# Renumbering of the spare node windows: dummy slots, the padding-step column, and the sizes of hT, aggT and products[1]

A Trainium2 kernel in raw Bass, reviewed for correctness before it was run.

## The reference

~~~python
import numpy as np
import jax
import jax.numpy as jnp
def _softmax(x, axis=-1):
    return jax.nn.softmax(x, axis=axis)
def _gelu(x):
    return jax.nn.gelu(x, approximate=True)
def _silu(x):
    return jax.nn.silu(x)
def _sigmoid(x):
    return jax.nn.sigmoid(x)
def _layernorm(x, axis=-1, eps=1e-05):
    m = jnp.mean(x, axis=axis, keepdims=True)
    v = jnp.var(x, axis=axis, keepdims=True)
    return (x - m) / jnp.sqrt(v + eps)
def _scatter_add(tgt, idx, src, axis=0):
    return tgt.at[idx].add(src)
def _segment_sum(src, seg, n):
    return jax.ops.segment_sum(src, seg, n)
kernel_name = 'mk_gnn_resnorm_d1_gnn_r8_859a8e'
def setup_inputs(seed: int=0):
    np.random.seed(seed)
    _w = jnp.asarray
    def _rec_inputs():
        import jax
        import jax.numpy as jnp
        _gk = jax.random.key(seed)
        x = -0.0003713 + 1 * jax.random.normal(jax.random.fold_in(_gk, 1), (12500, 128), jnp.float32)
        src = jax.random.randint(jax.random.fold_in(_gk, 2), (200000,), 0, 12500, jnp.int32)
        dst = jax.random.randint(jax.random.fold_in(_gk, 3), (200000,), 0, 12500, jnp.int32)
        _o = jnp.argsort(dst, stable=True)
        src = src[_o]
        dst = dst[_o]
        edge_type_8 = jax.random.randint(jax.random.fold_in(_gk, 12), (200000,), 0, 8, jnp.int32)
        return (x, src, dst, edge_type_8)
    x, src, dst, edge_type_8 = _rec_inputs()
    def _L0_gnn_setup():
        import jax, jax.numpy as jnp
        import numpy as np
        N_NODES = 12500
        N_EDGES = 200000
        HIDDEN = 128
        N_REL = 8
        N_BASES = 8
        N_LAYERS = 2
        def _rgcn_conv(x, src, dst, et, basis, comp, root, bias):
            W = jnp.einsum('rb,bio->rio', comp, basis)
            xw = jnp.einsum('ni,rio->nro', x, W)
            msgs = xw[src, et]
            seg = dst * N_REL + et
            summed = jax.ops.segment_sum(msgs, seg, num_segments=N_NODES * N_REL)
            cnt = jax.ops.segment_sum(jnp.ones((msgs.shape[0],), x.dtype), seg, num_segments=N_NODES * N_REL)
            mean = summed / jnp.maximum(cnt, 1.0)[:, None]
            agg = mean.reshape(N_NODES, N_REL, HIDDEN).sum(axis=1)
            return agg + x @ root + bias
        key = jax.random.key(seed)
        ks = jax.random.split(key, 8)
        x = jax.random.normal(ks[0], (N_NODES, HIDDEN), dtype=jnp.float32)
        edge_index = jax.random.randint(ks[1], (2, N_EDGES), 0, N_NODES, dtype=jnp.int64)
        edge_type = jax.random.randint(ks[2], (N_EDGES,), 0, N_REL, dtype=jnp.int64)
        s = 1.0 / np.sqrt(HIDDEN)
        basis = jax.random.normal(ks[3], (N_LAYERS, N_BASES, HIDDEN, HIDDEN), dtype=jnp.float32) * s
        comp = jax.random.normal(ks[4], (N_LAYERS, N_REL, N_BASES), dtype=jnp.float32) * (1.0 / np.sqrt(N_BASES))
        root = jax.random.normal(ks[5], (N_LAYERS, HIDDEN, HIDDEN), dtype=jnp.float32) * s
        bias = jnp.zeros((N_LAYERS, HIDDEN), dtype=jnp.float32)
        return {'x': x, 'edge_index': edge_index, 'edge_type': edge_type, 'basis': basis, 'comp': comp, 'root': root, 'bias': bias}
    _L0_gnn_all = _L0_gnn_setup()
    _L0_gnn_in = {k: v for k, v in _L0_gnn_all.items() if k in ('basis', 'comp', 'root', 'bias')}
    del _L0_gnn_all
    return {'x': x, 'src': src, 'dst': dst, 'edge_type_8': edge_type_8, 'L0_gnn_basis': _L0_gnn_in['basis'], 'L0_gnn_comp': _L0_gnn_in['comp'], 'L0_gnn_root': _L0_gnn_in['root'], 'L0_gnn_bias': _L0_gnn_in['bias']}
def reference(x, src, dst, edge_type_8, L0_gnn_basis, L0_gnn_comp, L0_gnn_root, L0_gnn_bias):
    import jax
    import jax.numpy as jnp
    def _L0_gnn_ref(x, edge_index, edge_type, basis, comp, root, bias):
        import jax, jax.numpy as jnp
        import numpy as np
        N_NODES = 12500
        N_EDGES = 200000
        HIDDEN = 128
        N_REL = 8
        N_BASES = 8
        N_LAYERS = 2
        def _rgcn_conv(x, src, dst, et, basis, comp, root, bias):
            W = jnp.einsum('rb,bio->rio', comp, basis)
            xw = jnp.einsum('ni,rio->nro', x, W)
            msgs = xw[src, et]
            seg = dst * N_REL + et
            summed = jax.ops.segment_sum(msgs, seg, num_segments=N_NODES * N_REL)
            cnt = jax.ops.segment_sum(jnp.ones((msgs.shape[0],), x.dtype), seg, num_segments=N_NODES * N_REL)
            mean = summed / jnp.maximum(cnt, 1.0)[:, None]
            agg = mean.reshape(N_NODES, N_REL, HIDDEN).sum(axis=1)
            return agg + x @ root + bias
        src, dst = (edge_index[0], edge_index[1])
        h = x
        for l in range(N_LAYERS):
            h_new = _rgcn_conv(h, src, dst, edge_type, basis[l], comp[l], root[l], bias[l])
            h_new = jax.nn.relu(h_new)
            h = h_new + h
        return h
    edge_index = jnp.stack([src, dst])
    x = _layernorm(x + _L0_gnn_ref(x, edge_index, edge_type_8, L0_gnn_basis, L0_gnn_comp, L0_gnn_root, L0_gnn_bias), axis=-1)
    return x
_drawn_inputs = setup_inputs
def setup_inputs(seed=0):
    import zlib
    import numpy as np
    out = dict(_drawn_inputs(seed))
    spreads = {'L0_gnn_bias': (0.0, 0.1)}
    factors = {}
    for name, (base, spread) in spreads.items():
        noise = np.random.default_rng([zlib.crc32(name.encode()), seed]).standard_normal(out[name].shape)
        drawn = base * np.exp(spread * noise) if base else spread * noise
        out[name] = jnp.asarray(drawn.astype(out[name].dtype))
    for name, factor in factors.items():
        out[name] = (out[name] * factor).astype(out[name].dtype)
    return out
~~~

## The kernel before

This version passed the check below.

Parts that the change does not touch are left out, as marked.

~~~python
import numpy as np
import concourse.bass as bass
from concourse import mybir
from concourse.alu_op_type import AluOpType as ALU
from contextlib import ExitStack
F32 = mybir.dt.float32
I32 = mybir.dt.int32
BF16 = mybir.dt.bfloat16
ACT = mybir.ActivationFunctionType
P = 128
EPS = 1e-5
COUNT_BITS = 4095
TRUE_BY_SCHEDULE = "the schedule on the chip takes them from counts of tiles and windows, bounded by the shapes"
def build(nc, x, srcT, src_tail, etT, et_tail, dst_ends, dst, et, basis, comp, root, bias, out):
    N, H = x.shape
    E = dst.shape[0]
    LAYERS, RELS, BASES = comp.shape
    R = 128
    TILES = -(-E // R)
    FULL = E // R
    TAIL = E - FULL * R
    assert TAIL
    WIN = P
    WINDOWS = -(-N // WIN)
    BATCH = 8
    BATCHES = -(-(TILES + WINDOWS - 1) // BATCH)
    GROUPS = -(-BATCHES * BATCH // P)
    RING = 100
    HALF = RING // 2
    FLIGHT = 10
    GROUP = 5
    LAG = RING - FLIGHT
    ROUNDS = TILES // RING
    REST = TILES - ROUNDS * RING
    assert REST and ROUNDS >= 4 and HALF % FLIGHT == 0
    ROWS = 125
    COLS = E // ROWS
    assert ROWS * COLS == E
    TROWS = -(-TILES // P)
    TLAST = TILES - (TROWS - 1) * P
    CH = 512
    CHUNKS = -(-N // CH)
    SPAN = 2
    assert SPAN * P >= P + WINDOWS
    BIG = 100000.0
    assert max(TILES, GROUPS * P) <= COUNT_BITS
    NODE_TILES = -(-N // P)
    STAGES = 6
    UNROLL = 6
    SLOT_BUFS = 3
    SPARSE = 192
    DENSE = 2
    assert SPARSE % UNROLL == 0 and UNROLL // 2 == SLOT_BUFS and SPARSE < BATCHES
    slot_batch = [b for b in range(1, SPARSE, 2)] + [b for b in range(SPARSE, BATCHES) for _ in range(DENSE)]
    IN_LOOP = len(slot_batch)
    DUMMY = WINDOWS + 1
    COMPLETE_AT_LEAST = [min(WINDOWS, max(0, b * BATCH - (TILES - 1))) for b in slot_batch]
    SLOTS = max([WINDOWS] + [i + 1 + WINDOWS - c for i, c in enumerate(COMPLETE_AT_LEAST)])
    assert SLOTS > IN_LOOP and BATCHES * BATCH - (TILES - 1) >= WINDOWS
    NODES = (DUMMY + SLOT_BUFS) * WIN
    def width(c):
        return min(CH, N - c * CH)
    def parts(c):
        return [(k, min(P, width(c) - k)) for k in range(0, width(c), P)]
    def pieces(c):
        whole = width(c) // P * P
        return [q for q in ((0, P, whole), (whole, width(c) - whole, H)) if q[1] and q[2]]
    keys = nc.dram_tensor("keys", (TILES, R), F32).ap()
    counts = nc.dram_tensor("counts", (TILES, R), F32).ap()
    products = [nc.dram_tensor(f"products{n}", ((N, NODES)[n] * RELS, H), F32).ap() for n in range(LAYERS)]
    slot_col = nc.dram_tensor("slot_col", (SLOTS + 1, 1), I32).ap()
    idxT = nc.dram_tensor("idxT", (R, TILES), I32).ap()
    step_tile = nc.dram_tensor("step_tile", (GROUPS * P, 2), I32).ap()
    step_col = nc.dram_tensor("step_col", (GROUPS * P, 1), I32).ap()
    OFF0 = 13
    tile_step = nc.dram_tensor("tile_step", (16 + TROWS * P, 1), I32).ap()
    with ExitStack() as ctx:
        def sb(name, shape, dt=F32):
            return ctx.enter_context(nc.sbuf_tensor(name, shape, dt))
        def sem(name):
            return ctx.enter_context(nc.semaphore(name))
        hT = sb("hT", [P, NODES])
        aggT = sb("aggT", [P, NODES])
        hnew = sb("hnew", [P, SLOT_BUFS, WIN])
        third = sb("third", [P, RELS * H])
        ring = sb("ring", [P, RING * P])
        relnorm = sb("relnorm", [P, 2, GROUPS * P])
        W = sb("W", [P, LAYERS, RELS * H])
        onehot = sb("onehot", [P, 2 * BATCH, P])
        S = sb("S", [P, 2, BATCH * P])
        rows = sb("rows", [P, 2 * BATCH, P])
        idx_rest = sb("idx_rest", [P, REST], I32)
        iota = rows[:, 0:SPAN, :].rearrange("p k c -> p (k c)")
        seg_order = sb("seg_order", [P, P])
        ident = sb("ident", [P, P])
        ones = rows[:, SPAN, :]
        compB = rows[:, SPAN + 1, 0:LAYERS * RELS * BASES]
        part = sb("part", [P, 1])
        step_no = sb("step_no", [P, GROUPS])
        tile_base = sb("tile_base", [P, TROWS])
        rootW = sb("rootW", [P, LAYERS, H])
        biasT = sb("biasT", [P, LAYERS])
        idx = sb("idx", [P, 2, HALF], I32)
        sched_i = sb("sched_i", [TROWS, P], I32)
        before = sb("before", [TROWS, TROWS])
        carry = sb("carry", [TROWS, 1])
        offT = sb("offT", [P, TROWS])
        one_dd = sb("one_dd", [P, TROWS, 3], BF16)
        dd = sb("dd", [P, TROWS])
        found = sb("found", [P, GROUPS, 3])
        tmpg = sb("tmpg", [P, 3, GROUPS])
        win128 = sb("win128", [P, GROUPS])
        idxg = sb("idxg", [P, GROUPS], I32)
        stile = sb("stile", [P, GROUPS, 2], I32)
        scol = sb("scol", [P, GROUPS], I32)
        first_last = sb("first_last", [P, 4])
        ends = rows[:, SPAN + 2, 0:2 * RELS]
        bounds = rows[:, SPAN + 2, 2 * RELS:6 * RELS]
        init = rows[:, SPAN + 2, 6 * RELS:8 * RELS]
        NB = 8
        stats = W[:, 0, 0:NB * 24].rearrange("p (q i k) -> p q i k", q=NB, k=6)
        moments = W[:, 0, NB * 24:NB * 32].rearrange("p (q i k) -> p q i k", q=NB, k=2)
        rstd = W[:, 0, NB * 32:NB * 44].rearrange("p (q k i) -> p q k i", q=NB, k=3)
        epsc = sb("epsc", [P, 1])
        bank = [ctx.enter_context(nc.psum_tensor(f"bank{i}", [P, 512], F32)) for i in range(8)]
        PB = 2
        carry_psum, turned_psum = bank[3][0:TROWS, 256:257], bank[3][:, 264:264 + 2 * TROWS]
        seg_psum = bank[7][:, 0:P]
        a = 0
        def carve(n):
            nonlocal a
            v = aggT[0:ROWS, a:a + n]
            a += n
            return v
        dst_f = carve(COLS + 2)
        et_f = carve(COLS)
        keep = carve(COLS + 1)
        mine = carve(COLS)
        pair_f = aggT[0:ROWS, N - 2 * COLS:N]
        dst_i, et_i = dst_f.bitcast(I32), et_f.bitcast(I32)
        total = dst_f[:, 0:COLS]
        key, count = pair_f[:, 0:COLS], pair_f[:, COLS:2 * COLS]
        tile_nodes = aggT[0:TROWS, a:a + 2 * P].bitcast(I32).rearrange("p (k j) -> p k j", k=2)
        tile_win = aggT[0:TROWS, a + 2 * P:a + 4 * P].rearrange("p (k j) -> p k j", k=2)
        sched = aggT[0:TROWS, a + 4 * P:a + 8 * P].rearrange("p (k j) -> p k j", k=4)
        assert a + 8 * P <= N - 2 * COLS
        spare = relnorm[:, :, :].rearrange("p t s -> p (t s)")
# ... lines 148 to 155 left out
        at += 2 * TILES
        complete_i = ring[0:1, at:at + IN_LOOP].bitcast(I32)
        slots = ring[0:1, at + IN_LOOP:at + IN_LOOP + 5 * SLOTS].rearrange("a (k j) -> a k j", k=5)
        at += IN_LOOP + 5 * SLOTS
# ... lines 160 to 170 left out
        rows_out = x_in
        pair_in = aggT[:, 0:GROUPS * 2 * R].rearrange("p (b t s) -> p b t s", b=GROUPS, t=2)
        assert GROUPS * 2 * R <= N - 2 * COLS
        pad_row = rows[0:1, SPAN + 3:SPAN + 5, 0:R - TAIL]
# ... lines 175 to 213 left out
        layers = [Layer(n) for n in range(LAYERS)]
        def move_rows(eng, dram, sbuf, c, to_dram, done):
            whole = width(c) // P * P
            for lo, n, w in ((0, P, whole), (whole, width(c) - whole, width(c) - whole)):
                if w:
                    d = dram[c * CH + lo:c * CH + lo + w, :].rearrange("(t p) f -> p t f", p=n)
                    s = sbuf[0:n, lo:lo + w // n * H].rearrange("p (t f) -> p t f", f=H)
                    eng.dma_start(*((d, s) if to_dram else (s, d))).then_inc(done, 16)
        def store_rows(eng, dram, sbuf, c, done):
            move_rows(eng, dram, sbuf, c, True, done)
        def moves(c):
            return (width(c) >= P) + (width(c) % P > 0)
        def stores(k, upto=CHUNKS):
            return sum(moves(c) for c in range(k, upto, 4))
        def over_batches(eng, body, slots_of=None):
            for b in range(UNROLL):
                body(b, b, b >= 2)
                if slots_of and b % 2:
                    slots_of(b, b // 2, 1)
            turns = (SPARSE if slots_of else BATCHES) // UNROLL
            with eng.Fori(1, turns) as i:
                for u in range(UNROLL):
                    body(i * UNROLL + u, u, True)
                    if slots_of and u % 2:
                        slots_of(i * UNROLL + u, i * SLOT_BUFS + u // 2, 1, u // 2)
            for b in range(turns * UNROLL, BATCHES):
                body(b, b % UNROLL, True)
                if slots_of:
                    slots_of(b, slot_batch.index(b), DENSE)
        def last_slots(slots_of):
            for j in range(IN_LOOP, SLOTS, BATCH):
                slots_of(BATCHES, j, min(BATCH, SLOTS - j))
        def buffer_of(j, known):
            return j % SLOT_BUFS if isinstance(j, int) else known
        def slot_columns(engine, j, n):
            _, cols = nc.values_load_multi_w_load_instructions(
                slot_col[bass.ds(j, n), :].rearrange("s a -> a s"), engines=[engine],
                min_val=0, max_val=(DUMMY + SLOT_BUFS - 1) * WIN, skip_runtime_bounds_check_because=TRUE_BY_SCHEDULE)
            return cols
        def by_pool(L, c):
# ... lines 254 to 261 left out
        def tile_nodes_of(i):
            return slice(i * P, min(N, i * P + P))
        def stored_count(q):
            return len(range(q, NODE_TILES, STAGES))
        def tiles_of(c):
            return range(c * (CH // P), min(NODE_TILES, (c + 1) * (CH // P)))
        T_BANKS = (4, 5, 6, 7)
        LEAD = 8
        PER_CHUNK = RELS * BASES // LEAD
# ... lines 271 to 283 left out
        def factors(dve, v, c, link):
# ... lines 285 to 288 left out
            v.scalar_tensor_tensor(rstd[:, q, 2, 0:m], moments[:, q, 0:m, 0], -1.0, rstd[:, q, 1, 0:m],
                                   ALU.mult, ALU.mult).then_inc(ln_ready, 1)
        block = ctx.enter_context(nc.Block())
        @block.gpsimd
        def _(pool):
# ... lines 294 to 304 left out
            with nc.allow_non_contiguous_dma(reason="tables by step"):
                g.dma_start(tile_step[OFF0:OFF0 + TROWS * P, :].rearrange("(t j) a -> t (j a)", j=P), sched_i[:]
                            ).then_inc(tables_out, 16)
                g.dma_start(step_tile.rearrange("(g p) c -> p g c", p=P), stile[:]).then_inc(tables_out, 16)
                g.dma_start(step_col.rearrange("(g p) a -> p (g a)", p=P), scol[:]).then_inc(tables_out, 16)
                pool.wait_ge(tables_out, 48)
                g.dma_start(complete_i[:, 0:SPARSE // 2],
                            step_col.rearrange("(b s) a -> a b s", s=2 * BATCH)[:, 0:SPARSE // 2, BATCH]).then_inc(cols_in, 16)
                g.dma_start(complete_i[:, SPARSE // 2:SPARSE // 2 + BATCHES - SPARSE],
                            step_col.rearrange("(b s) a -> a b s", s=BATCH)[:, SPARSE:BATCHES, 0]).then_inc(cols_in, 16)
            pool.wait_ge(pairs_ready, 1)
            for half, (of_tiles, of_edges) in enumerate(((keys, key), (counts, count))):
# ... lines 317 to 320 left out
            for k in range(GROUPS):
                if k >= 2:
                    pool.wait_ge(pair_got[k % 2], 32 * (k // 2))
                for half, of_tiles in enumerate((keys, counts)):
                    g.indirect_dma_start(out=pair_in[:, k, half], out_offset=None, in_=of_tiles,
                                         in_offset=bass.IndirectOffsetOnAxis(ap=idxg[:, k:k + 1], axis=0)
                                         ).then_inc(pair_got[k % 2], 16)
            pool.wait_ge(slots_ready, 1)
            g.dma_start(slot_col.rearrange("(a j) c -> a (j c)", a=1), slot_i).then_inc(slots_out, 16)
            def gather(L, slot, index):
                g.indirect_dma_start(out=ring[0:R, slot * P:(slot + 1) * P], out_offset=None, in_=products[L.n],
                                     in_offset=bass.IndirectOffsetOnAxis(ap=index, axis=0)
                                     ).then_inc(L.got[slot // GROUP % (FLIGHT // GROUP)], 16)
# ... lines 334 to 347 left out
            for L in layers:
# ... lines 349 to 352 left out
                else:
                    pool.wait_ge(layers[0].weighted, BATCHES * BATCH)
                    _, needed = nc.values_load_multi_w_load_instructions(
                        slot_col[SLOTS:SLOTS + 1, :].rearrange("s a -> a s"), engines=[mybir.EngineType.Pool],
                        min_val=1, max_val=SLOTS, skip_runtime_bounds_check_because=TRUE_BY_SCHEDULE)
                    pool.wait_ge(slot_landed, needed[0] & COUNT_BITS)
                    pool.nop(nofuse=True)
# ... lines 360 to 367 left out
            L = layers[1]
            pool.wait_ge(L.added, BATCHES * BATCH)
            mine_c = [c for c in range(CHUNKS) if by_pool(L, c)]
            for i in range(len(mine_c) + 1):
                if i < len(mine_c):
                    w = nodes(mine_c[i])
                    g.tensor_scalar(aggT[:, w], aggT[:, w], 0.0, None, ALU.max).then_inc(L.relu_made, 1)
                if i:
                    w = nodes(mine_c[i - 1])
                    pool.wait_ge(L.relu_made, i)
                    g.tensor_tensor(hT[:, w], hT[:, w], aggT[:, w], ALU.add).then_inc(L.made_pool, 1)
        @block.sync
        def _(sp):
# ... lines 381 to 420 left out
            def pass_on(L, i, n, free, landings):
                if free:
                    _, done = nc.values_load_multi_w_load_instructions(
                        tile_step[bass.ds(i - LAG + OFF0 + 1, FLIGHT), :].rearrange("(k g) a -> a k g", g=GROUP)[:, :, GROUP - 1],
                        engines=[mybir.EngineType.SP], min_val=1, max_val=GROUPS * P,
                        skip_runtime_bounds_check_because=TRUE_BY_SCHEDULE)
                for k in range(0, n, GROUP):
                    of = min(GROUP, n - k)
                    if free:
                        sp.wait_ge(L.weighted, done[k // GROUP] & COUNT_BITS)
                        sp.nop(nofuse=True)
                    sp.wait_ge(L.got[k // GROUP], landings * GROUP - 16 * (GROUP - of))
# ... lines 433 to 443 left out
            for L in layers:
# ... lines 445 to 450 left out
                for i in range(0, REST, FLIGHT):
                    pass_on(L, ROUNDS * RING + i, min(FLIGHT, REST - i), True, 16 * ((ROUNDS * RING + i) // FLIGHT + 1))
                if L.n == 0:
                    load_idx(layers[1], 0, 0)
# ... lines 455 to 461 left out
        def _(act):
# ... lines 463 to 491 left out
            def start_agg(L, c):
                act.wait_ge(L.root_made, c + 1)
                s.activation(aggT[:, c * CH:c * CH + width(c)], bank[c % 2][:, 0:width(c)], ACT.Identity,
                             bias=biasT[:, L.n:L.n + 1]).then_inc(L.agg_ready, 1)
            for c in range(LEAD):
# ... lines 497 to 518 left out
            def weigh_batch(L, b, u, late):
                _, v = nc.values_load_multi_w_load_instructions(
                    step_tile[bass.ds(b * BATCH, BATCH), :].rearrange("(a s) c -> a (s c)", a=1),
                    engines=[mybir.EngineType.Activation], min_val=0, max_val=(RING - 1) * P,
                    skip_runtime_bounds_check_because=TRUE_BY_SCHEDULE)
                for k in range(BATCH):
                    if k % 4 == 0:
# ... lines 526 to 531 left out
            def keep_slots(b, first, n, known=0):
                L = layers[1]
                cols = slot_columns(mybir.EngineType.Activation, first, n)
                for k in range(n):
                    j, q = first + k, buffer_of(first + k, known)
                    if not isinstance(j, int) or j >= SLOT_BUFS:
                        act.wait_ge(L.stored[q], (j - q) // SLOT_BUFS * 16)
                        act.sem_inc(slot_landed, 1)
                    for half in range(2):
# ... lines 541 to 543 left out
                    act.wait_ge(L.root_made, j + 1)
                    s.activation(aggT[:, bass.ds(cols[k], WIN)], bank[6][:, 0:WIN], ACT.Identity,
                                 bias=biasT[:, L.n:L.n + 1]).then_inc(L.agg_ready, 1)
                    act.wait_ge(L.staged, j * 2 + 2)
                    act.dma_start(products[1].rearrange("(n r) f -> n (r f)", r=RELS)[bass.ds(cols[k], WIN), :],
                                  slot_stage[q]).then_inc(L.stored[q], 16)
            act.wait_ge(tables_out, 48)
            act.wait_ge(slots_out, 16)
            over_batches(act, lambda b, u, late: weigh_batch(layers[0], b, u, late), keep_slots)
            last_slots(keep_slots)
            for j in range(SLOTS, SLOTS + SLOT_BUFS):
                act.wait_ge(layers[1].stored[j % SLOT_BUFS], 16 * (j // SLOT_BUFS))
                act.sem_inc(slot_landed, 1)
            over_batches(act, lambda b, u, late: weigh_batch(layers[1], b, u, late))
            act.wait_ge(layers[1].scattered, 2 * BATCHES)
            for c in range(4):
                move_rows(act, x, final_x[:, c], c, False, x_again[c])
# ... lines 561 to 581 left out
        def _(pe):
# ... lines 583 to 635 left out
            def count_masks():
                pe.wait_ge(mask_made, TROWS)
                for k in range(GROUPS):
                    for i in range(min(k + 1, TROWS)):
                        m = mask[:, i, (k - i) * P:(k - i + 1) * P] if k - i < SPAN else ones_bf
                        last = t.matmul(bank[3][:, 3 * k:3 * k + 3], m, one_dd[:, i, :], start=(i == 0),
                                        stop=(i == min(k, TROWS - 1)))
                last.then_inc(mask_used, 1)
            def multiply_first(c):
# ... lines 645 to 670 left out
            L = layers[0]
# ... lines 672 to 694 left out
            def multiply_slots(b, first, n, known=0):
                L = layers[1]
                for k in range(n):
# ... lines 698 to 705 left out
                    if late:
                        pe.wait_ge(L.agg_ready, j)
                    t.matmul(bank[6][:, 0:WIN], rootW[:, 1, :], hnew[:, q], start=True, stop=True).then_inc(L.root_made, 1)
            pe.wait_ge(layers[0].agg_ready, CHUNKS)
            pe.wait_ge(w_kept, 2 * LAYERS)
            pe.wait_ge(table_kept, GROUPS)
            over_batches(pe, lambda b, u, late: scatter(layers[0], b, u), multiply_slots)
            last_slots(multiply_slots)
            pe.wait_ge(layers[0].added, BATCHES * BATCH)
            over_batches(pe, lambda b, u, late: scatter(layers[1], b, u))
            for c in range(CHUNKS):
# ... lines 717 to 726 left out
        def _(dve):
# ... lines 728 to 742 left out
            v.memset(epsc[:], EPS)
            v.memset(aggT[:, N:], 0.0)
            v.memset(hT[:, N:], 0.0)
            v.memset(runT, 0.0)
            dve.wait_ge(iota_done, 1)
            v.tensor_scalar(ident[:], iota[:, 0:P], part[:], None, ALU.is_equal)
            link(v.tensor_scalar(before[:], iota[0:TROWS, 0:TROWS], part[0:TROWS], None, ALU.is_gt))
            dve.sem_inc(const_done, 1)
            dve.wait_ge(turned_in, 64)
            link(v.scalar_tensor_tensor(src_all, src_all, float(RELS), et_all, ALU.mult, ALU.add))
            dve.sem_inc(idx_made, 1)
            dve.wait_ge(edges_in, 64)
            v.tensor_tensor(keep, dst_i[:, 1:COLS + 2], dst_i[:, 0:COLS + 1], ALU.is_equal)
            v.tensor_scalar(first_last[0:ROWS, 0:1], dst_i[:, 1:2], float(RELS), None, ALU.mult)
            v.tensor_scalar(first_last[0:ROWS, 1:2], dst_i[:, COLS:COLS + 1], float(RELS), None, ALU.mult)
            link(v.scalar_tensor_tensor(key, dst_i[:, 1:COLS + 1], float(RELS), et_i, ALU.mult, ALU.add))
            v.tensor_scalar(ends[0:ROWS, 0:RELS], iota[0:ROWS, 0:RELS], first_last[0:ROWS, 0:1], None, ALU.add)
            link(v.tensor_scalar(ends[0:ROWS, RELS:], iota[0:ROWS, 0:RELS], first_last[0:ROWS, 1:2], None, ALU.add))
            for r in range(2 * RELS):
                link(v.tensor_scalar(mine, key, ends[0:ROWS, r:r + 1], 0.0, ALU.is_equal, ALU.add,
                                     accum_out=bounds[0:ROWS, r:r + 1]))
            link(v.tensor_tensor(first_last[0:ROWS, 2:3], first_last[0:ROWS, 0:1], first_last[0:ROWS, 1:2], ALU.is_equal))
            v.tensor_scalar(bounds[0:ROWS, 2 * RELS:3 * RELS], ones[0:ROWS, 0:RELS], first_last[0:ROWS, 2:3], keep[:, 0:1],
                            ALU.mult, ALU.mult)
            link(v.tensor_scalar(bounds[0:ROWS, 3 * RELS:], ones[0:ROWS, 0:RELS], first_last[0:ROWS, 2:3],
                                 keep[:, COLS:COLS + 1], ALU.mult, ALU.mult))
            dve.sem_inc(bounds_to_pe, 1)
            link(v.tensor_copy(key, dst_i[:, 1:COLS + 1]))
            dve.wait_ge(tiles_in, 6 * 16)
            link(v.tensor_scalar(tile_nodes, tile_nodes, WIN.bit_length() - 1, None, ALU.logical_shift_right))
            link(v.tensor_copy(tile_win, tile_nodes))
            link(v.memset(tile_win[0:1, 1, 0:1], -1.0))
            link(v.scalar_tensor_tensor(sched[:, 0, :], tile_win[:, 0, :], -1.0, tile_win[:, 1, :], ALU.add, ALU.subtract))
            link(v.tensor_tensor_scan(sched[:, 1, :], ones[0:TROWS, :], sched[:, 0, :], 0.0, ALU.mult, ALU.add))
            dve.sem_inc(to_pe, 1)
            dve.wait_ge(bounds_from_pe, 1)
            link(v.tensor_copy(boundT[:, :, 0:ROWS], bank[2][0:RELS, :].rearrange("p (k c) -> p k c", k=4)[:, :, 0:ROWS]))
            v.tensor_tensor_scan(runT[:, 2, 0:ROWS], boundT[:, 2, 0:ROWS], boundT[:, 1, 0:ROWS], 0.0, ALU.mult, ALU.add)
            link(v.tensor_tensor_scan(runT[:, 3, 0:ROWS][:, ::-1], boundT[:, 3, 0:ROWS][:, ::-1],
                                      boundT[:, 0, 0:ROWS][:, ::-1], 0.0, ALU.mult, ALU.add))
            v.tensor_copy(runT[:, 0, 1:ROWS], runT[:, 2, 0:ROWS - 1])
            link(v.tensor_tensor(runT[:, 1, 0:ROWS - 1], runT[:, 2, 0:ROWS - 1], runT[:, 3, 1:ROWS], ALU.add))
            dve.sem_inc(bounds_to_pe, 1)
            dve.wait_ge(from_pe, 1)
            link(v.tensor_copy(carry[:], carry_psum))
            link(v.tensor_scalar(sched[:, 3, :], sched[:, 1, :], carry[:], None, ALU.add))
            link(v.tensor_tensor(sched[:, 2, :], tile_win[:, 0, :], sched[:, 3, :], ALU.subtract))
            link(v.tensor_copy(sched_i[:], sched[:, 2, :]))
            dve.sem_inc(to_pe, 1)
            dve.wait_ge(bounds_from_pe, 2)
            link(v.tensor_copy(init[0:ROWS, :], bank[2][0:ROWS, 0:2 * RELS]))
            dve.wait_ge(from_pe, 2)
            v.tensor_scalar(tmpg[:, 0, 0:1], part[:], float(TLAST), BIG, ALU.is_ge, ALU.mult)
            v.memset(one_dd[:, :, 0], 1.0)
            v.tensor_copy(ones_bf, ones[:])
            v.tensor_copy(dd[:], turned_psum[:, TROWS:2 * TROWS])
            link(v.tensor_copy(one_dd[:, :, 1], turned_psum[:, TROWS:2 * TROWS]))
            v.tensor_tensor(one_dd[:, :, 2], dd[:], one_dd[:, :, 1], ALU.subtract)
            link(v.tensor_tensor(offT[:], turned_psum[:, 0:TROWS], tile_base[:], ALU.subtract))
            link(v.tensor_tensor(offT[:, TROWS - 1:TROWS], offT[:, TROWS - 1:TROWS], tmpg[:, 0, 0:1], ALU.add))
            for i in range(TROWS):
                w = min(SPAN, GROUPS - i) * P
                v.tensor_scalar(mask[:, i, 0:w], iota[:, 0:w], offT[:, i:i + 1], None, ALU.is_ge).then_inc(mask_made, 1)
            def count_pairs(r):
                link(v.tensor_scalar(mine, et_i, float(r), None, ALU.is_equal))
                link(v.tensor_tensor_scan(total, keep[:, 0:COLS], mine, init[0:ROWS, r:r + 1], ALU.mult, ALU.add))
                link(v.tensor_tensor_scan(total[:, ::-1], keep[:, 1:COLS + 1][:, ::-1], total[:, ::-1],
                                          init[0:ROWS, RELS + r:RELS + r + 1], ALU.mult, ALU.max))
                link(v.copy_predicated(count, mine.bitcast(mybir.dt.uint32), total))
            count_pairs(0)
            dve.wait_ge(mask_used, 1)
            link(v.tensor_copy(found[:], bank[3][:, 0:3 * GROUPS].rearrange("p (g c) -> p g c", c=3)))
            tile1 = found[:, :, 0]
            link(v.tensor_tensor(tmpg[:, 2, :], found[:, :, 1], found[:, :, 2], ALU.add))
            link(v.tensor_tensor(tmpg[:, 0, :], tmpg[:, 2, :], step_no[:], ALU.add))
            v.tensor_scalar(win128[:], tmpg[:, 0, :], float(P), None, ALU.mult)
            v.tensor_scalar(scol[:], tmpg[:, 0, :], float(WINDOWS), float(WIN), ALU.min, ALU.mult)
            v.tensor_scalar(idxg[:], tile1, -1.0, None, ALU.add)
            v.tensor_copy(stile[:, :, 0], tile1)
            link(v.tensor_scalar(tmpg[:, 1, :], tile1, -1.0, None, ALU.add))
            for k in range(1, ROUNDS + 1):
                link(v.tensor_scalar(tmpg[:, 2, :], tile1, float(k * RING + 1), float(RING), ALU.is_ge, ALU.mult))
                link(v.tensor_tensor(tmpg[:, 1, :], tmpg[:, 1, :], tmpg[:, 2, :], ALU.subtract))
            link(v.tensor_scalar(stile[:, :, 1], tmpg[:, 1, :], float(P), None, ALU.mult))
            dve.sem_inc(sched_ready, 1)
            for r in range(1, RELS):
                count_pairs(r)
            dve.sem_inc(pairs_ready, 1)
            done, last, dummy, before_slot, moved = (slots[:, k, :] for k in range(5))
            dve.wait_ge(cols_in, 32)
            some = SPARSE // 2
            v.tensor_scalar(done[:, 0:some], complete_i[:, 0:some], 1.0 / WIN, None, ALU.mult)
            for k in range(DENSE):
                v.tensor_scalar(done[:, some:IN_LOOP].rearrange("a (b k) -> a b k", k=DENSE)[:, :, k],
                                complete_i[:, some:some + BATCHES - SPARSE], 1.0 / WIN, None, ALU.mult)
            v.memset(done[:, IN_LOOP:], float(WINDOWS))
            v.memset(last, 1.0)
            v.memset(before_slot[:, 0:1], 0.0)
            for k in range(SLOT_BUFS):
                at_k = len(range(k, SLOTS, SLOT_BUFS))
                ins = v.memset(dummy[:, k:k + (at_k - 1) * SLOT_BUFS + 1:SLOT_BUFS], float(DUMMY + k))
            link(ins)
            link(v.tensor_tensor_scan(last, last, done, 0.0, ALU.add, ALU.min))
            link(v.tensor_copy(before_slot[:, 1:], last[:, 0:SLOTS - 1]))
            v.tensor_tensor(moved, last, before_slot, ALU.subtract)
            link(v.tensor_tensor(before_slot, before_slot, dummy, ALU.subtract))
            link(v.tensor_tensor(before_slot, before_slot, moved, ALU.mult))
            link(v.tensor_tensor(before_slot, before_slot, dummy, ALU.add))
            v.tensor_scalar(slot_i[:, 0:SLOTS], before_slot, float(WIN), None, ALU.mult)
            link(v.tensor_scalar(moved, last, float(WINDOWS), 0.0, ALU.is_lt, ALU.add, accum_out=need))
            link(v.tensor_scalar(slot_i[:, SLOTS:], need, 1.0, None, ALU.add))
            dve.sem_inc(slots_ready, 1)
            for k in range(GROUPS):
                dve.wait_ge(pair_got[k % 2], 32 * (k // 2 + 1))
                v.tensor_scalar(pair_in[:, k, 0], pair_in[:, k, 0], win128[:, k:k + 1], None, ALU.subtract)
                link(v.tensor_scalar(pair_in[:, k, 1], pair_in[:, k, 1], 1.0, None, ALU.max))
                v.reciprocal(pair_in[:, k, 1], pair_in[:, k, 1]).then_inc(rel_made, 1)
            dve.wait_ge(table_kept, GROUPS)
            dve.wait_ge(tables_out, 48)
            dve.wait_ge(slots_out, 16)
            dve.wait_ge(w_kept, 2 * LAYERS)
            link(v.tensor_copy(seg_psum, seg_order[:]))
            def four_steps(L, b, u, half, late):
                if late:
                    dve.wait_ge(L.scattered, 2 * (b - 2) + half + 1)
                at = u % 2 * BATCH + half * 4
                keys = relnorm[0:R, 0, bass.ds(b * BATCH + half * 4, 4)].unsqueeze(2).to_broadcast([R, 4, P])
                v.tensor_tensor(onehot[0:R, at:at + 4, :], seg_psum[0:R].unsqueeze(1).to_broadcast([R, 4, P]), keys,
                                ALU.is_equal).then_inc(L.onehots, 1)
            def add_step(L, b, u, k, col, first):
                if k % 4 == 0:
                    dve.wait_ge(L.scattered, 2 * b + k // 4 + 1)
                if not first:
                    dve.wait_ge(L.added, b * BATCH + k)
                to = aggT[:, bass.ds(col, WIN)]
                v.tensor_tensor(to, to, bank[2 * (u % PB) + k // 4][:, k % 4 * P:(k % 4 + 1) * P],
                                ALU.add).then_inc(L.added, 1)
            def columns(b):
                _, cols = nc.values_load_multi_w_load_instructions(
                    step_col[bass.ds(b * BATCH, BATCH), :].rearrange("s a -> a s"), engines=[mybir.EngineType.DVE],
                    min_val=0, max_val=WINDOWS * WIN, skip_runtime_bounds_check_because=TRUE_BY_SCHEDULE)
                return cols
            def new_nodes(b, first, n, known=0):
                cols = slot_columns(mybir.EngineType.DVE, first, n)
                dve.wait_ge(layers[0].added, b * BATCH)
                for k in range(n):
                    j, q = first + k, buffer_of(first + k, known)
                    if not isinstance(j, int) or j >= SLOT_BUFS:
                        dve.wait_ge(layers[1].agg_ready, j - (SLOT_BUFS - 1))
                    w = bass.ds(cols[k], WIN)
                    v.scalar_tensor_tensor(hnew[:, q], aggT[:, w], 0.0, hT[:, w], ALU.max, ALU.add)
                    v.scalar_tensor_tensor(hT[:, w], aggT[:, w], 0.0, hT[:, w], ALU.max, ALU.add).then_inc(h_made, 1)
            AFTER = 1
            for L in layers:
                def body(b, u, late):
                    adding = not isinstance(b, int) or b >= AFTER
                    if isinstance(b, int) and b == AFTER:
                        dve.wait_ge(L.agg_ready, CHUNKS if L.n == 0 else SLOTS)
                    if adding:
                        cols = columns(b - AFTER)
                    for k in range(BATCH):
                        if k % 4 == 0:
                            four_steps(L, b, u, k // 4, late)
                        if adding:
                            add_step(L, b - AFTER, (u - AFTER) % UNROLL, k, cols[k],
                                     isinstance(b, int) and b == AFTER and k == 0)
                over_batches(dve, body, new_nodes if L.n == 0 else None)
                for b in range(BATCHES - AFTER, BATCHES):
                    cols = columns(b)
                    for k in range(BATCH):
                        add_step(L, b, b % UNROLL, k, cols[k], False)
                dve.wait_ge(L.added, BATCHES * BATCH)
                if L.n == 0:
                    last_slots(new_nodes)
            L = layers[1]
            for c in range(CHUNKS + 4):
                if c < CHUNKS and not by_pool(L, c):
                    w = nodes(c)
                    v.scalar_tensor_tensor(hT[:, w], aggT[:, w], 0.0, hT[:, w], ALU.max, ALU.add).then_inc(L.made, 1)
                if 2 <= c < CHUNKS + 2:
                    variance(dve, v, c - 2, link)
                if c >= 4:
                    factors(dve, v, c - 4, link)
def kernel(x, src, dst, edge_type_8, L0_gnn_basis, L0_gnn_comp, L0_gnn_root, L0_gnn_bias):
    import concourse.bacc as bacc
    from concourse.bass_utils import run_bass_kernel_spmd
    src, dst, et = np.asarray(src), np.asarray(dst), np.asarray(edge_type_8)
    rows = 128
    full = src.shape[0] // rows * rows
    arrays = {
        "x": np.asarray(x),
        "srcT": np.ascontiguousarray(src[:full].reshape(-1, rows).T),
        "src_tail": np.ascontiguousarray(src[full:]),
        "etT": np.ascontiguousarray(et[:full].reshape(-1, rows).T),
        "et_tail": np.ascontiguousarray(et[full:]),
        "dst_ends": np.ascontiguousarray(dst[:full].reshape(-1, rows)[:, [0, -1]].T),
# ... lines 939 to 944 left out
    args = [nc.dram_tensor(k, a.shape, mybir.dt.from_np(a.dtype), kind="ExternalInput").ap() for k, a in arrays.items()]
    out = nc.dram_tensor("out", arrays["x"].shape, F32, kind="ExternalOutput").ap()
# ... lines 947 to 950 left out
~~~

## The change

The change moves the three dummy slot windows to directly after the real windows, so that `hT` and the layer-1 `products` table end at the last dummy window. The column that absorbs padding steps moves behind them and exists only in `aggT`, which is the only tensor that padding steps touch. The schedule code sends every step with a window number of `WINDOWS` or more to that column. The completion counts read back from `step_col` are clamped to `WINDOWS` again.

~~~diff
--- before.py
+++ after.py
@@ -52,13 +52,13 @@
     DENSE = 2
     assert SPARSE % UNROLL == 0 and UNROLL // 2 == SLOT_BUFS and SPARSE < BATCHES
     slot_batch = [b for b in range(1, SPARSE, 2)] + [b for b in range(SPARSE, BATCHES) for _ in range(DENSE)]
     IN_LOOP = len(slot_batch)
-    DUMMY = WINDOWS + 1
+    DUMMY = WINDOWS
     COMPLETE_AT_LEAST = [min(WINDOWS, max(0, b * BATCH - (TILES - 1))) for b in slot_batch]
     SLOTS = max([WINDOWS] + [i + 1 + WINDOWS - c for i, c in enumerate(COMPLETE_AT_LEAST)])
     assert SLOTS > IN_LOOP and BATCHES * BATCH - (TILES - 1) >= WINDOWS
-    NODES = (DUMMY + SLOT_BUFS) * WIN
+    NODES = (WINDOWS + SLOT_BUFS) * WIN
     def width(c):
         return min(CH, N - c * CH)
     def parts(c):
         return [(k, min(P, width(c) - k)) for k in range(0, width(c), P)]
@@ -79,9 +79,9 @@
             return ctx.enter_context(nc.sbuf_tensor(name, shape, dt))
         def sem(name):
             return ctx.enter_context(nc.semaphore(name))
         hT = sb("hT", [P, NODES])
-        aggT = sb("aggT", [P, NODES])
+        aggT = sb("aggT", [P, NODES + WIN])
         hnew = sb("hnew", [P, SLOT_BUFS, WIN])
         third = sb("third", [P, RELS * H])
         ring = sb("ring", [P, RING * P])
         relnorm = sb("relnorm", [P, 2, GROUPS * P])
@@ -815,9 +815,11 @@
             tile1 = found[:, :, 0]
             link(v.tensor_tensor(tmpg[:, 2, :], found[:, :, 1], found[:, :, 2], ALU.add))
             link(v.tensor_tensor(tmpg[:, 0, :], tmpg[:, 2, :], step_no[:], ALU.add))
             v.tensor_scalar(win128[:], tmpg[:, 0, :], float(P), None, ALU.mult)
-            v.tensor_scalar(scol[:], tmpg[:, 0, :], float(WINDOWS), float(WIN), ALU.min, ALU.mult)
+            link(v.tensor_scalar(tmpg[:, 1, :], tmpg[:, 0, :], float(WINDOWS), float(SLOT_BUFS), ALU.is_ge, ALU.mult))
+            link(v.scalar_tensor_tensor(tmpg[:, 1, :], tmpg[:, 0, :], float(WINDOWS), tmpg[:, 1, :], ALU.min, ALU.add))
+            v.tensor_scalar(scol[:], tmpg[:, 1, :], float(WIN), None, ALU.mult)
             v.tensor_scalar(idxg[:], tile1, -1.0, None, ALU.add)
             v.tensor_copy(stile[:, :, 0], tile1)
             link(v.tensor_scalar(tmpg[:, 1, :], tile1, -1.0, None, ALU.add))
             for k in range(1, ROUNDS + 1):
@@ -830,12 +832,12 @@
             dve.sem_inc(pairs_ready, 1)
             done, last, dummy, before_slot, moved = (slots[:, k, :] for k in range(5))
             dve.wait_ge(cols_in, 32)
             some = SPARSE // 2
-            v.tensor_scalar(done[:, 0:some], complete_i[:, 0:some], 1.0 / WIN, None, ALU.mult)
+            v.tensor_scalar(done[:, 0:some], complete_i[:, 0:some], 1.0 / WIN, float(WINDOWS), ALU.mult, ALU.min)
             for k in range(DENSE):
                 v.tensor_scalar(done[:, some:IN_LOOP].rearrange("a (b k) -> a b k", k=DENSE)[:, :, k],
-                                complete_i[:, some:some + BATCHES - SPARSE], 1.0 / WIN, None, ALU.mult)
+                                complete_i[:, some:some + BATCHES - SPARSE], 1.0 / WIN, float(WINDOWS), ALU.mult, ALU.min)
             v.memset(done[:, IN_LOOP:], float(WINDOWS))
             v.memset(last, 1.0)
             v.memset(before_slot[:, 0:1], 0.0)
             for k in range(SLOT_BUFS):
@@ -879,9 +881,9 @@
                                 ALU.add).then_inc(L.added, 1)
             def columns(b):
                 _, cols = nc.values_load_multi_w_load_instructions(
                     step_col[bass.ds(b * BATCH, BATCH), :].rearrange("s a -> a s"), engines=[mybir.EngineType.DVE],
-                    min_val=0, max_val=WINDOWS * WIN, skip_runtime_bounds_check_because=TRUE_BY_SCHEDULE)
+                    min_val=0, max_val=NODES, skip_runtime_bounds_check_because=TRUE_BY_SCHEDULE)
                 return cols
             def new_nodes(b, first, n, known=0):
                 cols = slot_columns(mybir.EngineType.DVE, first, n)
                 dve.wait_ge(layers[0].added, b * BATCH)
~~~

## The check

The check is the build for the chip, then a run in the instruction-level simulator with its race detector on. The run must end, and the outputs must be finite and agree with the reference within bounds. The ways it can end:

A. it passes
B. a data race: two accesses to the same memory (SBUF, PSUM or DRAM) that nothing orders, a PSUM bank conflict among them
C. a semaphore race: a wait that different increments can meet, or an increment or clear that is not ordered with a wait and can change what the wait sees
D. deadlock or hang: instructions wait on each other for ever, whether the build finds the cycle, the simulator stops, or the run times out
E. NaN or inf turns up in an output or on the way
F. wrong values: finite, but they differ from the reference by more than the check allows
G. a read of memory that was never written or still holds another tile's data, or an access out of bounds
H. the build refuses the kernel: no space, an operand or instruction that the hardware rules do not allow, or a check of the builder such as low-precision accumulation
I. the chip stops the program with an error

## The review, before the run

**Numbers.** TILES is 1563, WINDOWS 98, BATCHES 208, and there are 1664 steps in GROUPS = 13. Before, windows 0–97 were real, 98 took padding, 99–101 were dummies, and NODES was 13056. Now 98–100 are dummies, 101 takes padding, and NODES is 12928. `aggT` has NODES + WIN = 13056 columns, as before.

**Bounds.**
- `columns` loads at most NODES = 12928. `aggT[:, bass.ds(col, WIN)]` then ends at 13056, exactly the width of `aggT`.
- `slot_columns` keeps `(DUMMY + SLOT_BUFS - 1) * WIN` = 12800, so accesses end at 12928. That fits `hT`, `aggT` and the 12928 node rows of `products[1]`.
- `add_step` is the only visible user of the padding column, and it touches `aggT` alone. The narrower `hT` is therefore never indexed at window 101.

**Schedule arithmetic.** The first new line gives 3 where the window is at least 98, and the second adds `min(window, 98)`. Real steps keep their window, and padding steps get 101. The multiply by 128 gives 12928, exact in fp32 and in the I32 output. The window values are integers, and `win128` already relied on that. With the last tile at 1562, at least steps 1660–1663 are padding.

**Ordering on the Vector engine.** The Trainium skill's page "VectorE: DVE Perf Modes" says that a same-engine read-after-write needs a semaphore.
- Both new writes of `tmpg[:, 1, :]` are wrapped in `link`, so each following read is ordered.
- `scol` then reads `tmpg[:, 1, :]` unlinked, and the later `link(v.tensor_scalar(tmpg[:, 1, :], tile1, ...))` overwrites it. This is write-after-read on one in-order engine.
- The passing version has the same form twice. `moved` reads `before_slot` just before `before_slot` is rewritten, and `new_nodes` reads `hT[:, w]` for `hnew` and then writes `hT[:, w]`.
- `scol` itself completes before the later links and before `dve.sem_inc(sched_ready, 1)`, as before.

**Completion counts.** `complete_i` may now hold 12928 where it held 12544. `done` multiplies by 1/128 and takes the minimum with 98, so 101 becomes 98. The latest batch start read is step 1656, likely before any padding, and the clamp covers it if it is not. `last`, `moved`, `need` and the count in `slot_i[:, SLOTS:]` keep their old values, so the Pool's wait on `slot_landed` is unchanged.

**Dummy windows.** `dummy` is `DUMMY + k` with k = j mod 3, so each dummy window still belongs to one buffer q. Reuse in `aggT` is ordered by `agg_ready` at least j − 2, and in `products[1]` by `stored[q]`. Window 97 ends at column 12544, where dummy 98 starts, so they do not overlap. Gather indices stay below 12500·8, so late dummy stores cannot meet a gathered row. Padding adds at 101 stay apart from the Activation engine's writes at 98–100.

**Initial contents.** `v.memset(aggT[:, N:], 0.0)` and `v.memset(hT[:, N:], 0.0)` use open slices and cover the new layout, column 101 included. SLOTS is 202, so each dummy is updated about 35 times. That is the same recursion from zero as before, and it stays finite.

**Semaphores.** No count changes except the link chain, which grows by two with its own waits. SLOTS, IN_LOOP and COMPLETE_AT_LEAST do not depend on DUMMY.

**Space and operands.** SBUF use falls by 512 bytes per partition. Every operator pattern used is either already present in the kernel or a plain two-operator form: is_ge then mult, mult then min, and min then add with the output over the second input.

**Least trust.** The place is the reuse of `tmpg[:, 1, :]` around `scol`, together with the exact-fit bound `max_val=NODES`. Both close on the lines quoted. What remains is a use of NODES or of column 98 in the omitted lines, and nothing visible suggests one.

Chances: A 94%, B 1.5%, C 0.5%, D 0.5%, E 0.5%, F 1%, G 1%, H 0.7%, I 0.3%.

Forecast: A

## The result

The version failed with a data race.

~~~text
RaceCondition: Single-core race (core 0)
WRITE(tmpg) without proper synchronization with prior op READ(tmpg) which is DVE instruction #87, but this WRITE is only synchronized with DVE instructions through #86.
Prior Instruction I-14619 : DVE TensorScalarPtr wait:S[dve_step]>=50 out=[dt.int32@scol_set:[[13, 128], [1, 13]]] in=[dt.float32@tmpg_set+13:[[39, 128], [1, 13]], 128] op0=AluOpType.mult reverse0=False op1=AluOpType.bypass reverse1=False apply_transpose=False is_tensor_scalar_addr=False is_scalar_tensor_tensor=False is_tensor_tensor_scan=False negate_second_output=False 
Current Instruction I-14622 : DVE TensorScalarPtr out=[dt.float32@tmpg_set+13:[[39, 128], [1, 13]]] in=[dt.float32@found_set:[[39, 128], [3, 13]], -1] op0=AluOpType.add reverse0=False op1=AluOpType.bypass reverse1=False apply_transpose=False is_tensor_scalar_addr=False is_scalar_tensor_tensor=False is_tensor_tensor_scan=False negate_second_output=False  update:S[dve_step]++1
~~~

## The repair

A later version passed the same check. Against the failing version:

~~~diff
--- before.py
+++ after.py
@@ -812,19 +812,19 @@
             count_pairs(0)
             dve.wait_ge(mask_used, 1)
             link(v.tensor_copy(found[:], bank[3][:, 0:3 * GROUPS].rearrange("p (g c) -> p g c", c=3)))
             tile1 = found[:, :, 0]
             link(v.tensor_tensor(tmpg[:, 2, :], found[:, :, 1], found[:, :, 2], ALU.add))
             link(v.tensor_tensor(tmpg[:, 0, :], tmpg[:, 2, :], step_no[:], ALU.add))
             v.tensor_scalar(win128[:], tmpg[:, 0, :], float(P), None, ALU.mult)
             link(v.tensor_scalar(tmpg[:, 1, :], tmpg[:, 0, :], float(WINDOWS), float(SLOT_BUFS), ALU.is_ge, ALU.mult))
             link(v.scalar_tensor_tensor(tmpg[:, 1, :], tmpg[:, 0, :], float(WINDOWS), tmpg[:, 1, :], ALU.min, ALU.add))
-            v.tensor_scalar(scol[:], tmpg[:, 1, :], float(WIN), None, ALU.mult)
+            link(v.tensor_scalar(scol[:], tmpg[:, 1, :], float(WIN), None, ALU.mult))
             v.tensor_scalar(idxg[:], tile1, -1.0, None, ALU.add)
             v.tensor_copy(stile[:, :, 0], tile1)
             link(v.tensor_scalar(tmpg[:, 1, :], tile1, -1.0, None, ALU.add))
             for k in range(1, ROUNDS + 1):
                 link(v.tensor_scalar(tmpg[:, 2, :], tile1, float(k * RING + 1), float(RING), ALU.is_ge, ALU.mult))
                 link(v.tensor_tensor(tmpg[:, 1, :], tmpg[:, 1, :], tmpg[:, 2, :], ALU.subtract))
             link(v.tensor_scalar(stile[:, :, 1], tmpg[:, 1, :], float(P), None, ALU.mult))
             dve.sem_inc(sched_ready, 1)
             for r in range(1, RELS):
~~~

## Why

The fault is a write-after-read on row 1 of `tmpg` that no semaphore orders. Three printed places make it:

- `v.tensor_scalar(scol[:], tmpg[:, 1, :], float(WIN), None, ALU.mult)` reads row 1 and is not wrapped in `link`.
- `v.tensor_scalar(idxg[:], tile1, -1.0, None, ALU.add)` and `v.tensor_copy(stile[:, :, 0], tile1)` follow, and neither is linked.
- `link(v.tensor_scalar(tmpg[:, 1, :], tile1, -1.0, None, ALU.add))` overwrites row 1.

The message names exactly this pair. `tmpg_set+13` with a row step of 39 is row 1 of `[P, 3, GROUPS]` with GROUPS = 13. The prior instruction I-14619 multiplies it into `scol_set`. The current one, I-14622, writes row 1 from `found_set` plus -1. The numbers 14619 to 14622 fit the four consecutive lines.

The body of `link` is left out, but the message shows its effect. A linked instruction increments `dve_step`, and a wait on that count appears on a later instruction.

The linked `scalar_tensor_tensor` before `scol` is evidently #86. Its count is what `wait:S[dve_step]>=50` on I-14619 waits for. I-14619 itself is #87 and increments nothing. I-14622 prints no wait of its own, so the newest completion known when it starts is #86. The tool says so: "this WRITE is only synchronized with DVE instructions through #86". Linking the writer, as the code does, only lets later instructions wait for it. It does not make it wait for an earlier reader.

The version before did not have this hazard. There `scol` read `tmpg[:, 0, :]`, and no printed line writes row 0 after that. Row 1 had its first use at the `tile1` line. The change borrowed row 1 as scratch for the padding column. That put a reader in front of an overwrite which until then had needed no ordering.

The repair changes one line: `link(v.tensor_scalar(scol[:], tmpg[:, 1, :], float(WIN), None, ALU.mult))`. The read now increments `dve_step`. By the same mechanism the wait lands on the following line, so everything from `idxg` on, the overwrite included, starts after `scol` has finished reading. This is real ordering by completion, so it cures the reported race and does not merely hide it. Scratch in a row of its own would also remove the conflict (not run).

The rest of the change has no part in the failure. The move of `DUMMY`, the new width of `hT`, the clamps on `done` and `max_val=NODES` are all unchanged in the version that passed.

One point is not settled. The version that passed before also has unlinked readers just ahead of a writer: `moved` before the rewrite of `before_slot`, and `hnew` before the rewrite of `hT`. In both, the writer comes directly after the reader and itself reads the range that it overwrites. The overwrite of `tmpg[:, 1, :]` reads `found` instead and comes three instructions after the reader. Either difference may be why the tool lets the two pass; no run shown separates them.

## On a chip

Harm on a chip is an open question and was not run. The Trainium skill's page "VectorE: DVE Perf Modes" measures stale data for a same-engine read after a write with no semaphore, but gives no measurement for a write after a read, and the engine takes its instructions in order. If the overwrite did get ahead, `scol` could be computed from tile numbers in place of windows, and additions would then go to wrong columns; that follows from the code.

## The review in hindsight

The review found the exact pair of instructions and then dismissed it: "This is write-after-read on one in-order engine." and "The passing version has the same form twice." The first assumes that the detector takes program order on one engine as ordering for this kind of hazard. The second was not checked closely. In both precedents the writer follows the reader at once and reads the range that it overwrites; the overwrite of `tmpg[:, 1, :]` does neither.

A closer precedent stood a few lines below. In the loop over `ROUNDS`, `tmpg[:, 2, :]` is overwritten from `tile1` on each trip, and its reader, `link(v.tensor_tensor(tmpg[:, 1, :], tmpg[:, 1, :], tmpg[:, 2, :], ALU.subtract))`, is linked. `count_pairs` likewise links the readers of `mine` before the next call rewrites it. Against these, `scol` is an unlinked reader with no link between it and the overwrite.

The remark that `scol` completes before the later links does not help: the first of those links is the overwrite itself, and no wait makes it start after `scol` completes. The review did name this reuse as least trusted, yet gave B only 1.5%. Its bounds and schedule arithmetic agree with the repaired version's pass.

## What to carry to other kernels

When a change borrows a scratch row, look forward from the last reader to the next write of that row, and find a completion wait that covers the reader. In this kernel a `link` on the writer does not order it after an earlier unlinked reader, and the race detector reported that even on one engine. Before taking a passing line as precedent, compare the whole shape: how far apart reader and writer stand, and whether the writer also reads what it overwrites.
